# Element type of the dispatched-row buffer `dbuf` and of every DMA that fills, scatters into or reads it

A Trainium2 kernel in raw Bass, reviewed for correctness before it was run.

## The reference

~~~python
import numpy as np
import jax
import jax.numpy as jnp
def _softmax(x, axis=-1):
    return jax.nn.softmax(x, axis=axis)
def _gelu(x):
    return jax.nn.gelu(x, approximate=True)
def _silu(x):
    return jax.nn.silu(x)
def _sigmoid(x):
    return jax.nn.sigmoid(x)
def _layernorm(x, axis=-1, eps=1e-05):
    m = jnp.mean(x, axis=axis, keepdims=True)
    v = jnp.var(x, axis=axis, keepdims=True)
    return (x - m) / jnp.sqrt(v + eps)
def _scatter_add(tgt, idx, src, axis=0):
    return tgt.at[idx].add(src)
def _segment_sum(src, seg, n):
    return jax.ops.segment_sum(src, seg, n)
kernel_name = 'mk_vit_tower_postln_d1_tok_img768_r4_d5e3ba'
def setup_inputs(seed: int=0):
    np.random.seed(seed)
    _w = jnp.asarray
    def _rec_inputs():
        import jax
        import jax.numpy as jnp
        _rk = jax.random.key(seed)
        x = -0.000356955 + 1 * jax.random.normal(jax.random.fold_in(_rk, 1), (64, 3, 96, 96), jnp.float32)
        return x
    x = _rec_inputs()
    def _L0_tok_setup():
        import jax, jax.numpy as jnp
        import numpy as np
        IMAGE_SIZE = 224
        PATCH = 16
        HIDDEN = 192
        C = 3
        key = jax.random.key(seed)
        k1, k2, k3 = jax.random.split(key, 3)
        img = jax.random.normal(k1, (128, C, IMAGE_SIZE, IMAGE_SIZE), dtype=jnp.float32)
        d_in = C * PATCH * PATCH
        bound = 1.0 / np.sqrt(d_in)
        W = jax.random.uniform(k2, (HIDDEN, d_in), jnp.float32, -bound, bound)
        b = jax.random.uniform(k3, (HIDDEN,), jnp.float32, -bound, bound)
        return {'img': img, 'W': W, 'b': b}
    _L0_tok_all = _L0_tok_setup()
    _L0_tok_in = {k: v for k, v in _L0_tok_all.items() if k in ('W', 'b')}
    del _L0_tok_all
    def _L0_attn_setup():
        import jax, jax.numpy as jnp
        import numpy as np
        B, N, C, H = (4, 512, 192, 12)
        D = C // H
        SCALE = D ** (-0.5)
        key = jax.random.key(seed)
        k1, k2, k3 = jax.random.split(key, 3)
        x = jax.random.normal(k1, (B, N, C), dtype=jnp.float32)
        w_qkv = jax.random.normal(k2, (C, 3 * C), dtype=jnp.float32) * 0.02
        w_proj = jax.random.normal(k3, (C, C), dtype=jnp.float32) * 0.02
        b_proj = jnp.zeros((C,), dtype=jnp.float32)
        temperature = jnp.ones((H, 1, 1), dtype=jnp.float32) * 0.5
        return {'x': x, 'w_qkv': w_qkv, 'w_proj': w_proj, 'b_proj': b_proj, 'temperature': temperature}
    _L0_attn_all = _L0_attn_setup()
    _L0_attn_in = {k: v for k, v in _L0_attn_all.items() if k in ('w_qkv', 'w_proj', 'b_proj', 'temperature')}
    del _L0_attn_all
    def _L0_ffn_setup():
        import jax, jax.numpy as jnp
        import numpy as np
        D = 192
        I = 768
        E = 8
        K = 2
        LIMIT = 10.0
        VOCAB = 8192
        def _expert(xf, W1, W2, W3):
            gate = jnp.minimum(xf @ W1, LIMIT)
            up = jnp.clip(xf @ W3, -LIMIT, LIMIT)
            return jax.nn.silu(gate) * up @ W2
        key = jax.random.key(seed)
        ks = jax.random.split(key, 10)
        s = 0.02
        return {'x': jax.random.normal(ks[0], (1, 512, D), dtype=jnp.float32), 'input_ids': jax.random.randint(ks[1], (1, 512), 0, VOCAB, dtype=jnp.int64), 'gate_w': jax.random.normal(ks[2], (D, E), dtype=jnp.float32) * s, 'gate_bias': jnp.zeros((E,), dtype=jnp.float32), 'w1': jax.random.normal(ks[3], (E, D, I), dtype=jnp.float32) * s, 'w2': jax.random.normal(ks[4], (E, I, D), dtype=jnp.float32) * s, 'w3': jax.random.normal(ks[5], (E, D, I), dtype=jnp.float32) * s, 'w1s': jax.random.normal(ks[6], (D, I), dtype=jnp.float32) * s, 'w2s': jax.random.normal(ks[7], (I, D), dtype=jnp.float32) * s, 'w3s': jax.random.normal(ks[8], (D, I), dtype=jnp.float32) * s}
    _L0_ffn_all = _L0_ffn_setup()
    _L0_ffn_in = {k: v for k, v in _L0_ffn_all.items() if k in ('input_ids', 'gate_w', 'gate_bias', 'w1', 'w2', 'w3', 'w1s', 'w2s', 'w3s')}
    del _L0_ffn_all
    return {'x': x, 'L0_tok_W': _L0_tok_in['W'], 'L0_tok_b': _L0_tok_in['b'], 'L0_attn_w_qkv': _L0_attn_in['w_qkv'], 'L0_attn_w_proj': _L0_attn_in['w_proj'], 'L0_attn_b_proj': _L0_attn_in['b_proj'], 'L0_attn_temperature': _L0_attn_in['temperature'], 'L0_ffn_input_ids': _L0_ffn_in['input_ids'], 'L0_ffn_gate_w': _L0_ffn_in['gate_w'], 'L0_ffn_gate_bias': _L0_ffn_in['gate_bias'], 'L0_ffn_w1': _L0_ffn_in['w1'], 'L0_ffn_w2': _L0_ffn_in['w2'], 'L0_ffn_w3': _L0_ffn_in['w3'], 'L0_ffn_w1s': _L0_ffn_in['w1s'], 'L0_ffn_w2s': _L0_ffn_in['w2s'], 'L0_ffn_w3s': _L0_ffn_in['w3s']}
def reference(x, L0_tok_W, L0_tok_b, L0_attn_w_qkv, L0_attn_w_proj, L0_attn_b_proj, L0_attn_temperature, L0_ffn_input_ids, L0_ffn_gate_w, L0_ffn_gate_bias, L0_ffn_w1, L0_ffn_w2, L0_ffn_w3, L0_ffn_w1s, L0_ffn_w2s, L0_ffn_w3s):
    import jax
    import jax.numpy as jnp
    def _L0_tok_ref(img, W, b):
        import jax, jax.numpy as jnp
        import numpy as np
        IMAGE_SIZE = 224
        PATCH = 16
        HIDDEN = 192
        C = 3
        B, Cc, H, Wd = img.shape
        hp, wp = (H // PATCH, W // PATCH if False else Wd // PATCH)
        hp = H // PATCH
        x = img.reshape(B, Cc, hp, PATCH, wp, PATCH)
        x = x.transpose(0, 2, 4, 1, 3, 5)
        x = x.reshape(B, hp * wp, Cc * PATCH * PATCH)
        return jnp.einsum('bld,hd->blh', x, W) + b
    def _L0_attn_ref(x, w_qkv, w_proj, b_proj, temperature):
        import jax, jax.numpy as jnp
        import numpy as np
        B, N, C, H = (4, 512, 192, 12)
        D = C // H
        SCALE = D ** (-0.5)
        b, n, c = x.shape
        h, d = (H, c // H)
        qkv = (x @ w_qkv).reshape(b, n, 3, h, d)
        q, k, v = jnp.moveaxis(qkv, 2, 0)
        q = q.transpose(0, 2, 1, 3)
        k = k.transpose(0, 2, 1, 3)
        v = v.transpose(0, 2, 1, 3)
        attn = jnp.einsum('bhnd,bhmd->bhnm', q, k) * SCALE
        eye = jnp.eye(n, dtype=attn.dtype)
        attn = attn * (1.0 - temperature[None] * eye)
        attn = jax.nn.softmax(attn, axis=-1)
        out = jnp.einsum('bhnm,bhmd->bhnd', attn, v)
        out = out.transpose(0, 2, 1, 3).reshape(b, n, c)
        return out @ w_proj + b_proj
    def _L0_ffn_ref(x, input_ids, gate_w, gate_bias, w1, w2, w3, w1s, w2s, w3s):
        import jax, jax.numpy as jnp
        import numpy as np
        D = 192
        I = 768
        E = 8
        K = 2
        LIMIT = 10.0
        VOCAB = 8192
        def _expert(xf, W1, W2, W3):
            gate = jnp.minimum(xf @ W1, LIMIT)
            up = jnp.clip(xf @ W3, -LIMIT, LIMIT)
            return jax.nn.silu(gate) * up @ W2
        B, T, _ = x.shape
        flat = x.reshape(-1, D)
        N = flat.shape[0]
        scores = jnp.sqrt(jax.nn.softplus(flat @ gate_w))
        routed_scores = scores + gate_bias
        _, indices = jax.lax.top_k(routed_scores, K)
        weights = jnp.take_along_axis(scores, indices, axis=1)
        weights = weights / jnp.clip(weights.sum(axis=-1, keepdims=True), 1e-06)
        combine = jnp.zeros((N, E), dtype=weights.dtype)
        combine = combine.at[jnp.arange(N)[:, None], indices].add(weights)
        y = _expert(flat, w1s, w2s, w3s)
        gate_h = jnp.minimum(jnp.einsum('td,edi->eti', flat, w1), LIMIT)
        up_h = jnp.clip(jnp.einsum('td,edi->eti', flat, w3), -LIMIT, LIMIT)
        h = jax.nn.silu(gate_h) * up_h
        out_e = jnp.einsum('eti,eid->etd', h, w2)
        routed = jnp.einsum('etd,te->td', out_e, combine)
        return (y + routed).reshape(B, T, D)
    h = _L0_tok_ref(x, L0_tok_W, L0_tok_b)
    h = _layernorm(h + _L0_attn_ref(h, L0_attn_w_qkv, L0_attn_w_proj, L0_attn_b_proj, L0_attn_temperature), axis=-1)
    h = _layernorm(h + _L0_ffn_ref(h, L0_ffn_input_ids, L0_ffn_gate_w, L0_ffn_gate_bias, L0_ffn_w1, L0_ffn_w2, L0_ffn_w3, L0_ffn_w1s, L0_ffn_w2s, L0_ffn_w3s), axis=-1)
    return h
_drawn_inputs = setup_inputs
def setup_inputs(seed=0):
    import zlib
    import numpy as np
    out = dict(_drawn_inputs(seed))
    spreads = {'L0_attn_b_proj': (0.0, 0.1),
     'L0_attn_temperature': (0.5, 0.6),
     'L0_ffn_gate_bias': (0.0, 0.51)}
    factors = {'L0_attn_w_qkv': 4.354,
     'L0_attn_w_proj': 4.45,
     'L0_ffn_gate_w': 5.397,
     'L0_ffn_w1': 3.711,
     'L0_ffn_w2': 3.677,
     'L0_ffn_w3': 3.674,
     'L0_ffn_w1s': 3.535,
     'L0_ffn_w2s': 3.529,
     'L0_ffn_w3s': 3.521}
    for name, (base, spread) in spreads.items():
        noise = np.random.default_rng([zlib.crc32(name.encode()), seed]).standard_normal(out[name].shape)
        drawn = base * np.exp(spread * noise) if base else spread * noise
        out[name] = jnp.asarray(drawn.astype(out[name].dtype))
    for name, factor in factors.items():
        out[name] = (out[name] * factor).astype(out[name].dtype)
    return out
~~~

## The kernel before

This version produced NaN or inf:

~~~text
NonfiniteError: arena has 5 nan elements, 0.007398200757575758%
~~~

Parts that the change does not touch are left out, as marked.

~~~python
from contextlib import ExitStack
import numpy as np
import concourse.bass as bass
from concourse import mybir
ALU = mybir.AluOpType
ACT = mybir.ActivationFunctionType
AX = mybir.AxisListType
F32 = mybir.dt.float32
F16 = mybir.dt.float16
I32 = mybir.dt.int32
IMAGES, CHAN, SIDE, PATCH = 64, 3, 96, 16
GRID = SIDE // PATCH
N = GRID * GRID
TOKENS = IMAGES * N
D_IN = CHAN * PATCH * PATCH
C = 192
KI = D_IN // 128
HC = C // 2
HEADS, HD = 12, 16
HH = 3
TRIPLES = HEADS // HH
RT = 64 + HH * HD
ROWS = HH * N
G = 8
GT = G * N
GROUPS = IMAGES // G
TM = 96
GTILES = GT // TM
E, I = 8, 768
IC = I // 128
XT = 128
SHT = TOKENS // XT
RTILES = (2 * TOKENS + E * (XT - 1)) // XT
ALLT = SHT + RTILES
SH1 = 12
SCALE = HD ** -0.5
EPS = 1e-5
LIMIT = 10.0
SILU_LIMIT = LIMIT / (1.0 + float(np.exp(-LIMIT)))
BIG = 1e30
C1 = 128
C2 = C - C1
UPW = 2 * I
DNW = IC * C
STW = 2 * UPW + DNW
TAIL, MAIN, DOWN = 0, UPW, 2 * UPW
MAIN_LO, DOWN_LO = STW, STW + UPW
WF = STW + UPW + DNW
XS = 1024.0
HS = 256.0
WS = 2.0 ** 14
SILU_S, CLIP_HI, CLIP_LO, H_S, Y_S = range(5)
NSC = 5
ROUTE_G = 20
ROUTE_GS = 9
HX = 4 * C1
DX = HX + 16
HW = DX // 2
ROW_ID, ROW_W = HX // 2, HX // 2 + 1
# ... lines 60 to 65 left out
PAR, PAR_W = _columns([
    ("wtok", KI * C), ("wq", 2 * 2 * RT), ("wk", 2 * 2 * RT), ("wv", 2 * C), ("wproj", 2 * C),
    ("btok", 2), ("bproj", 2), ("wgate", 2 * E), ("temp", TRIPLES), ("gbias", E)])
TOK_W = PAR["wtok"][1]
WARM = 16
CON, CON_W = _columns([
    ("ident", 128), ("before", XT), ("eye", N), ("qmask", HH), ("omask", HH), ("rank8", E),
    ("rowid", SHT), ("padid", 1), ("steps", SHT), ("tileno", RTILES), ("upto", E * E), ("below", E * E)])
def build_program(nc, xT, params, consts, w_all, out, xbuf, xb16, dbuf, ybuf, rbuf):
    ctx = ExitStack()
    def sb(name, shape, dt=F32):
        return ctx.enter_context(nc.sbuf_tensor(name, shape, dt))
    def sem(name):
        return ctx.enter_context(nc.semaphore(name))
    with ctx:
        W16 = sb("W16", [128, (E + 1) * WF], F16)
        stage = sb("stage", [128, STW])
        mains = stage[:, MAIN:STW], W16[:, E * WF:(E + 1) * WF].bitcast(F32)[:, 0:UPW + DNW]
# ... lines 84 to 89 left out
        shc = sb("shc", [128, NSC])
        tile_w = sb("tile_w", [1, RTILES], I32)
        sct = sb("sct", [128, NSC, RTILES])
        ones = sb("ones", [128, 128])
        mhalf = sb("mhalf", [128, 3 * E])
# ... lines 95 to 97 left out
        rout = sb("rout", [TM, GTILES, 3, E])
        ones16 = sb("ones16", [128, XT], F16)
        before16 = sb("before16", [128, XT], F16)
        both = sb("both", [128, SHT * E], F16)
        pos = sb("pos", [XT, 2, SHT], I32)
        wgt = sb("wgt", [XT, 2, SHT])
        slot_raw = sb("slot", [XT, RTILES * 2])
        slot_ys = sb("slot_ys", [XT, RTILES])
        fnm = sb("fnm", [128, SHT])
        fstats = sb("fstats", [128, SHT, 6])
# ... lines 108 to 110 left out
        A_SIZES = [("xin", (128, KI, GT)), ("hT", (HC, 2, G, 64)), ("qblk", (RT, 2, G, ROWS)), ("kT", (RT, 2, 2, GT)),
# ... lines 112 to 117 left out
        B_FROM = sum(int(np.prod(dict(A_SIZES)[n][1:])) for n in ("xin", "hT", "qblk", "kT"))
        F_SIZES = [("xT16", 4 * XT), ("hhT1", I), ("sg", I), ("hhT0", I), ("up", I), ("hsp0", I), ("yy", 2 * C)]
        H_FROM = sum(n for _, n in F_SIZES)
        arena = sb("arena", [128, max(arena_w + HW, H_FROM + SHT * (HW + C))])
        def view(v, shape):
            if len(shape) == 1:
                return v
# ... lines 125 to 127 left out
        A = {}
        zero = arena[:, arena_w:arena_w + HW]
        for name, shape in A_SIZES:
            n = int(np.prod(shape[1:]))
            a_at[name] = at
            A[name] = view(arena[0:shape[0], at:at + n], shape[1:])
            at += n
        xin, hT, qblk, kT, h0b, vv, oT, tmask, h1T = (A[n] for n in ("xin", "hT", "qblk", "kT", "h0b", "vv", "oT",
                                                                     "tmask", "h1T"))
        S, PT = [A["S0"], A["S1"]], [A["PT0"], A["PT1"]]
        smax, ssum, h1g, stats, mv, veps, rstd, ntemp = (A[n] for n in ("smax", "ssum", "h1g", "stats", "mv", "veps",
                                                                        "rstd", "ntemp"))
        def over(name, offset, shape, dt=F32):
            n = int(np.prod(shape)) * (2 if dt == F16 else 4) // 4
            v = arena[:, a_at[name] + offset:a_at[name] + offset + n]
            return view(v.bitcast(F16) if dt == F16 else v, shape)
        f_at = dict(zip([n for n, _ in F_SIZES], np.cumsum([0] + [n for _, n in F_SIZES]).tolist()))
        def front(name, shape, dt=F32):
            at = f_at[name]
            v = arena[:, at:at + dict(F_SIZES)[name]]
            return view(v.bitcast(F16) if dt == F16 else v, shape)
        PSP = 1536
        xT16 = front("xT16", (2, 2, 2, XT), F16)
        sg, up = front("sg", (I,)), front("up", (I,))
        hsp = [front("hsp0", (2, 2, I // 2), F16), view(par[:, PSP:PSP + I].bitcast(F16), (2, 2, I // 2))]
        assert PSP + I <= PAR["wproj"][0]
        yy = front("yy", (2, C))
        hhT = [front(f"hhT{b}", (2, 2, IC // 2, XT), F16) for b in range(2)]
        h16_raw = arena[:, H_FROM:H_FROM + SHT * HW]
        h16 = view(h16_raw.bitcast(F16), (SHT, DX))
        h16_id = view(h16_raw.bitcast(I32), (SHT, HW))[:, :, ROW_ID]
        h16_w = view(h16_raw, (SHT, HW))[:, :, ROW_W]
        h16_pad = view(h16_raw, (SHT, HW))[:, :, ROW_W + 1:HW]
        h1 = acc = view(arena[:, H_FROM + SHT * HW:H_FROM + SHT * (HW + C)], (SHT, C))
        assert H_FROM <= B_FROM
        h16g = view(W16[0:TM, E * WF + 2 * (UPW + DNW):(E + 1) * WF], (GTILES, HX))
        slot = view(slot_raw[:, :], (RTILES, 2))
        slot16 = view(slot_raw[:, :].bitcast(F16), (RTILES, 4))
        assert 2 * WF == SHT * 2 * C * 2
        fin = view(W16[:, WF:3 * WF].bitcast(F32), (SHT, 2, C))
        SE = SHT * E
        def routing(at, *shape):
            return view(par[:, at:at + int(np.prod(shape))], shape)
        R3 = routing(0, SHT, 3, E)
        own_at = 3 * SE
        small_at = 9 * SE
        assert small_at + 3 * RTILES + 2 * SHT + 5 * E <= PSP and RTILES * E <= 3 * SE
        bank = [ctx.enter_context(nc.psum_tensor(f"bank{i}", [128, 512], F32)) for i in range(8)]
        wtotal = bank[5][:, 500:501]
        logits = bank[4][0:TM, 440:440 + GTILES * E]
        logits_last = bank[5][0:TM, 400:400 + GTILES * E]
        wtotal_last = bank[6][:, 256:257]
        def P(name):
            a, b = PAR[name]
            return par[:, a:b]
        def K(name):
            a, b = CON[name]
            return con[:, a:b]
        wtok = P("wtok").rearrange("p (c n) -> p c n", c=KI)
        wq = P("wq").rearrange("p (c t n) -> p c t n", c=2, t=2)
        wk = P("wk").rearrange("p (c t n) -> p c t n", c=2, t=2)
        wv = P("wv").rearrange("p (c n) -> p c n", c=2)
        wproj = P("wproj").rearrange("p (t n) -> p t n", t=2)
        wgate = P("wgate").rearrange("p (c n) -> p c n", c=2)
        ident = K("ident")
        s_wtok = sem("embedding_in")
        s_ones = sem("ones_made")
        s_par = sem("params_in")
# ... lines 196 to 254 left out
        s_mark = sem("second_choice_marked")
        s_scat = [sem(f"rows_dispatched{r}") for r in range(4)]
        s_xl = [sem(f"x_in{i}") for i in range(2)]
        s_ud = sem("up_done")
# ... lines 259 to 295 left out
        def tiles_from(eng, lo, hi, body):
# ... lines 297 to 299 left out
            if (hi - lo) // 2 > 0:
                with eng.Fori(0, (hi - lo) // 2) as it:
                    body(it * 2 + lo, 0)
                    body(it * 2 + (lo + 1), 1)
            if (hi - lo) % 2:
                body(hi - 1, 0)
        SH2 = SH1 + RTILES
        ZPART = RTILES // (GROUPS - 2)
        BATCHES = [(0, 6), (6, 12), (12, 18)]
        LATE = SHT - 2
        NORMS = [(0, 6), (6, 12), (12, LATE), (LATE, SHT)]
        RUNS = [(0, 0, 9), (0, 9, SHT), (1, 0, 9), (1, 9, SHT)]
        EMBED_AFTER = (1, 2, 4, 5, 6, 7)
        ROUTER_AFTER = (4, 5, 7)
        COUNT_AT = 4
        WEIGHTS_AT = COUNT_AT + 2
        STRAIGHT = SH1
        block = ctx.enter_context(nc.Block())
        @block.sync
        def _(sp):
            def load_group(g):
                sp.dma_start(xin, xT[:, :, bass.ds(g * GT, GT)].rearrange("c p n -> p c n")).then_inc(s_xin, 16)
            def load_main(e, odd):
                sp.dma_start(mains[odd], w_all[bass.ds(e, 1), :, MAIN:STW]
                             .rearrange("o p n -> p (o n)")).then_inc(s_wmain[odd], 16)
            def load_tail(e):
                sp.dma_start(stage[:, TAIL:MAIN], w_all[bass.ds(e, 1), :, TAIL:MAIN]
                             .rearrange("o p n -> p (o n)")).then_inc(s_wtail, 16)
            def zero_rows(tile, tiles):
                sp.dma_start(dbuf[bass.ds(tile * XT, tiles * XT), :].rearrange("(t p) n -> p t n", p=128),
                             zero.bitcast(F16).rearrange("p (o n) -> p o n", o=1).to_broadcast([128, tiles, DX])
                             ).then_inc(s_zfill, 16)
            def store_group(g):
                sp.wait_ge(s_h1, g * GTILES + GTILES)
                sp.dma_start(xbuf[bass.ds(g * GT, GT), :].rearrange("(t p) n -> p t n", p=TM),
                             h1g).then_inc(s_h1o, 16)
            def store_split(g):
                sp.wait_ge(s_h16, g + 1)
                sp.dma_start(xb16[bass.ds(g * GT, GT), :].rearrange("(t p) n -> p t n", p=TM),
                             h16g).then_inc(s_x16o, 16)
            def store_choice(g):
                sp.wait_ge(s_rc, g + 1)
                sp.dma_start(rbuf[bass.ds(g * GT, GT), :].rearrange("(t p) n -> p t n", p=TM),
                             rout[:, :, :, :].rearrange("p t w e -> p t (w e)")).then_inc(s_rco, 16)
            sp.dma_start(par[:, 0:TOK_W], params[:, 0:TOK_W]).then_inc(s_wtok, 16)
            load_group(0)
            sp.dma_start(par[:, TOK_W:PAR_W], params[:, TOK_W:PAR_W]).then_inc(s_par, 16)
            sp.dma_start(con[:, :], consts).then_inc(s_par, 16)
            load_main(0, 0)
            load_tail(0)
            sp.wait_ge(s_tok, 2)
            load_group(1)
            load_main(1, 1)
            sp.wait_ge(s_pad, 1)
            zero_rows(ZPART * (GROUPS - 2), RTILES - ZPART * (GROUPS - 2))
            def group(g, odd, load=True, choice=True, store=True, main=True):
                if load:
                    sp.wait_ge(s_tok, g * 2 + 4)
                    load_group(g + 2)
                wait_apart(sp, s_wlo, g * 2 + 1)
                load_tail(g + 1)
# ... lines 361 to 375 left out
            group(GROUPS - 2, 0, load=False)
            def turn_x(n, b, rows):
                if not (isinstance(n, int) and n < 2):
                    wait_apart(sp, s_ud, n * 4 - 4)
                sp.dma_start_transpose(xT16[:, b].rearrange("p z c n -> p (z c) n"), rows).then_inc(s_xl[b], 16)
            def shared_rows(n):
                return xb16[bass.ds(n * XT, XT), :]
            def turn_h(i, b):
                for q in range(2):
# ... lines 385 to 393 left out
            def load_split(q):
                lo, hi = BATCHES[q]
                sp.dma_start(h16[:, lo:hi, 0:HX], xb16[lo * XT:hi * XT, :].rearrange("(k p) n -> p k n", p=XT)
                             ).then_inc(s_x16in[q], 16)
            sp.wait_ge(s_tok, 2 * GROUPS)
            store_split(GROUPS - 2)
            sp.wait_ge(s_x16o, 16 * (GROUPS - 1))
            turn_x(0, 0, shared_rows(0))
            turn_x(1, 1, shared_rows(1))
            group(GROUPS - 1, 1, load=False, store=False, choice=False, main=False)
            store_group(GROUPS - 1)
            store_choice(GROUPS - 2)
            sp.wait_ge(s_h1o, 16 * GROUPS)
            sp.wait_ge(s_lgr, GROUPS)
            sp.wait_ge(s_pj, GROUPS * GTILES)
            load_split(0)
            load_split(1)
            turn_x(2, 0, shared_rows(2))
            turn_h(0, 0)
            store_split(GROUPS - 1)
            load_h1(0)
            turn_x(3, 1, shared_rows(3))
            turn_h(1, 1)
            sp.wait_ge(s_x16o, 16 * GROUPS)
            load_split(2)
            turn_x(4, 0, shared_rows(4))
            turn_h(2, 0)
            load_h1(1)
            turn_x(5, 1, shared_rows(5))
            turn_h(3, 1)
            load_h1(2)
            def next_x(skipped):
                def body(n, b):
                    turn_x(n, b, shared_rows(n - skipped))
                    turn_h(n - 2, b)
                return body
            def load_slots(t, b):
                turn_x(t + SH1, b, dbuf[bass.ds(t * XT, XT), 0:HX])
                sp.dma_start(slot16[:, bass.ds(t, 1), :], dbuf[bass.ds(t * XT, XT), HX:HX + 4]
                             .rearrange("p (o n) -> p o n", o=1)).then_inc(s_sl[b], 16)
            def next_slots(n, b):
                load_slots(n - SH1, b)
                turn_h(n - 2, b)
            tiles_from(sp, 6, SH1, next_x(0))
            turn_h(SH1 - 2, SH1 % 2)
            for (c, lo, hi), done in zip(RUNS, s_scat):
                sp.wait_ge(done, 16 * (hi - lo))
            load_slots(0, SH1 % 2)
            tiles_from(sp, SH1 + 1, SH2, next_slots)
            tiles_from(sp, SH2, ALLT, next_x(RTILES))
            for i in range(ALLT - 2, ALLT):
                turn_h(i, i % 2)
            for q, (lo, hi) in enumerate(NORMS):
                if hi < SHT:
                    sp.wait_ge(s_fn, q + 1)
                else:
                    sp.wait_ge(s_fnl, 1)
                sp.dma_start(out[lo * XT:hi * XT, :].rearrange("(k p) n -> p k n", p=XT),
                             acc[:, lo:hi, :]).then_inc(s_fo, 16)
            sp.wait_ge(s_fo, 16 * len(NORMS))
        @block.tensor
        def _(pe):
            def embed(g, mt):
                def wait():
                    if mt == 0:
                        pe.wait_ge(s_xin, g * 16 + 16)
                    if not first(g):
                        pe.wait_ge(s_v, g * 2)
                def chunk(c):
# ... lines 463 to 590 left out
            def U(i, b, off):
                wait_apart(pe, s_xl[b], x_landed(i, b))
                for n in range(2):
                    for k in range(2):
# ... lines 595 to 598 left out
                        for z, (lo, tail, at) in enumerate(parts):
                            m = pe.matmul(bank[2 * k + n][:, 0:I // 2], xT16[:, b, lo, tail, :],
                                          W16[:, bass.ds(off + at + col, I // 2)],
                                          start=(z == 0), stop=(z == len(parts) - 1))
                        m.then_inc(s_ud, 1)
            def D(i, b, off, summing=False):
# ... lines 605 to 610 left out
                for ic in range(IC):
                    for z, (lo, at) in enumerate(((0, DOWN), (0, DOWN_LO), (1, DOWN))):
                        m = pe.matmul(bank[6][:, 0:C], hhT[b][:, ic // 3, lo, ic % 3, :], W16[:, bass.ds(off + at + ic * C, C)],
                                      start=(ic == 0 and z == 0), stop=(ic == IC - 1 and z == 2))
                m.then_inc(s_yd, 1)
            def shared(i):
                return 0
            def expert_of(i):
                return pe.value_load(tile_w[0:1, bass.ds(i - SH1, 1)], min_val=0, max_val=E * WF)
            def step(i, b, prev, cur, counting=False, summing=False):
                cur = cur(i)
# ... lines 622 to 667 left out
            for i in range(1, COUNT_AT + 2):
                step(i, i % 2, shared, shared, counting=(i == COUNT_AT), summing=(i == COUNT_AT + 1))
            tiles_from(pe, COUNT_AT + 2, SH1, lambda i, b: step(i, b, shared, shared))
            pe.wait_ge(s_pos, 2)
            pe.wait_ge(s_wlo, 2 * (E + 1))
            for i in (SH1, SH1 + 1):
                step(i, i % 2, shared, expert_of)
            tiles_from(pe, SH1 + 2, SH2, lambda i, b: step(i, b, expert_of, expert_of))
            for i in (SH2, SH2 + 1):
                step(i, i % 2, expert_of, shared)
# ... lines 678 to 682 left out
        def _(act):
            AC = nc.scalar
# ... lines 685 to 734 left out
            def weights_hi(e, odd, parts=(0, 1)):
                wait_apart(act, s_ws, e + 1)
                for part in parts:
                    a, b, staged = ((MAIN, STW, mains[odd]), (TAIL, MAIN, stage[:, TAIL:MAIN]))[part]
                    AC.activation(W16[:, bass.ds(e * WF + a, b - a)], staged, ACT.Copy,
                                  scale=wscale[:, 0:1]).then_inc(s_whi, 1)
            def weights_squares(e, odd):
                if isinstance(e, int) and e == E:
                    act.wait_ge(s_wlo, 2 * E)
                wait_apart(act, s_wtail, e * 16 + 16)
                AC.activation(W16[:, bass.ds(e * WF + TAIL, UPW)], stage[:, TAIL:MAIN], ACT.Square,
                              accum_out=wsq[:, 1:2]).then_inc(s_wm, 1)
                wait_apart(act, s_wmain[odd], e * 8 + 16 - 8 * odd)
                AC.activation(W16[:, bass.ds(e * WF + MAIN, UPW + DNW)], mains[odd], ACT.Square,
                              accum_out=wsq[:, 0:1]).then_inc(s_wm, 1)
            def group(g, odd, start=False, last=False):
# ... lines 751 to 772 left out
            def scale(i, c):
                if isinstance(i, int) and (i < SH1 or i >= SH2):
                    return shc[:, c:c + 1]
                return sct[:, c, bass.ds(i - SH1, 1)]
            def silu(i, col):
                for n in range(2):
# ... lines 779 to 790 left out
            def y_out(i, b, reused=True):
                if reused:
                    act.wait_ge(s_yo[b], (i - (SH1 + b)) * 8)
                act.wait_ge(s_wy, i - (SH1 - 1))
                wait_apart(act, s_yd, i + 1)
                AC.activation(yy[:, b, :], bank[6][:, 0:C], ACT.Copy,
                              scale=slot_ys[:, bass.ds(i - SH1, 1)]).then_inc(s_y, 1)
            def final_norm(q):
                lo, hi = NORMS[q]
# ... lines 800 to 832 left out
            weights_hi(E, 0)
            tiles_from(act, WEIGHTS_AT, SH1, lambda i, b: step(i, b, False))
            act.wait_ge(s_pos, 2)
            for i in range(SH1, SH1 + 4):
# ... lines 837 to 851 left out
        def _(dve):
            V = nc.vector
# ... lines 854 to 919 left out
            def choice(g):
# ... lines 921 to 927 left out
                cube = lambda i: rl[:, i, :].rearrange("p (t e) -> p t e", t=GTILES)
                over_t = lambda v: v.rearrange("p (o e) -> p o e", o=1).to_broadcast([TM, GTILES, E])
                over_e = lambda v: v.rearrange("p (t o) -> p t o", o=1).to_broadcast([TM, GTILES, E])
                dve.wait_ge(s_lgr, g + 1)
                dve.wait_ge(s_ra, g * 3 + 3)
# ... lines 933 to 985 left out
            def weights_scale(e, total):
# ... lines 987 to 993 left out
                dve.wait_ge(s_wst, e * 4 + 3)
                V.tensor_copy(rscale[:, bass.ds(e, 1)], wstat[:, 2:3])
                V.reciprocal(wstat[:, 3:4], wstat[:, 2:3]).then_inc(s_wst, 1)
                dve.wait_ge(s_wst, e * 4 + 4)
                V.tensor_scalar(wscale[:, 0:1], wstat[:, 3:4], WS, None, ALU.mult).then_inc(s_ws, 1)
            def weights_lo_main(e, odd):
                dve.wait_ge(s_whi, e * 2 + 1)
                V.scalar_tensor_tensor(out=W16[:, bass.ds(e * WF + STW, UPW + DNW)], in0=mains[odd],
                                       scalar=wscale[:, 0:1], in1=W16[:, bass.ds(e * WF + MAIN, UPW + DNW)],
                                       op0=ALU.mult, op1=ALU.subtract).then_inc(s_wlo, 1)
            def weights_lo_tail(e):
                dve.wait_ge(s_whi, e * 2 + 2)
                tail = W16[C2:128, bass.ds(e * WF + TAIL, UPW)]
                V.scalar_tensor_tensor(out=tail, in0=stage[C2:128, TAIL:MAIN], scalar=wscale[C2:128, 0:1], in1=tail,
                                       op0=ALU.mult, op1=ALU.subtract).then_inc(s_wlo, 1)
# ... lines 1009 to 1037 left out
            def scale(i, c):
                return sct[:, c, bass.ds(i - SH1, 1)]
            def h_lo(i, b, col):
                for q in range(2):
# ... lines 1042 to 1055 left out
            def y_add(i, t):
                dve.wait_ge(s_yd, i + 1)
                V.scalar_tensor_tensor(out=acc[:, bass.ds(t, 1), :].rearrange("p o n -> p (o n)"), in0=bank[6][:, 0:C],
                                       scalar=shc[:, Y_S:Y_S + 1],
                                       in1=h1[:, bass.ds(t, 1), 0:C].rearrange("p o n -> p (o n)"),
                                       op0=ALU.mult, op1=ALU.add).then_inc(s_y, 1)
            def step(i, b, cur, aside=None):
# ... lines 1063 to 1093 left out
            cube = lambda i: routing(3 * SE + i * SE, SHT, E)
            over_k = lambda v: v.rearrange("p (o e) -> p o e", o=1).to_broadcast([XT, SHT, E])
            chosen = [R3[:, :, c, :] for c in range(2)]
            score = R3[:, :, 2, :]
# ... lines 1098 to 1103 left out
            def positions():
                dve.wait_ge(s_cnt, 1)
                rows = routing(3 * SE, SHT + 1, E)
                V.tensor_copy(rows.rearrange("p k e -> p (k e)"), bank[7][:, 2 * XT:2 * XT + SE + E]).then_inc(s_cntr, 1)
                dve.wait_ge(s_cntr, 1)
                count = rows[:, SHT, :]
                ge, sq = cube(2).rearrange("p k e -> p (k e)").rearrange("p (e s) -> p e s", e=E), routing(3 * SE + 3 * SE, E, E)
                link(V.tensor_tensor(ge, count.rearrange("p (e o) -> p e o", o=1).to_broadcast([XT, E, SHT]),
                                     K("steps").rearrange("p (o s) -> p o s", o=1).to_broadcast([XT, E, SHT]), ALU.is_gt))
                link(V.tensor_reduce(nt, ge, AX.X, ALU.add))
                link(V.tensor_tensor(sq, nt.rearrange("p (o f) -> p o f", o=1).to_broadcast([XT, E, E]),
                                     K("below").rearrange("p (e f) -> p e f", e=E), ALU.mult))
                link(V.tensor_reduce(base, sq, AX.X, ALU.add))
                link(V.tensor_tensor(rows[:, 0:SHT, :], rows[:, 0:SHT, :], over_k(base), ALU.add))
                for c in range(2):
                    link(V.tensor_tensor(cube(2 + c), chosen[c], rows[:, 0:SHT, :], ALU.mult), wait=(c == 1))
                for c in range(2):
                    link(V.tensor_reduce(posf[c], cube(2 + c), AX.X, ALU.add), wait=(c == 1))
# ... lines 1122 to 1124 left out
            def tile_tables():
                sq = routing(3 * SE + 3 * SE, E, E)
                link(V.tensor_tensor(sq, nt.rearrange("p (o f) -> p o f", o=1).to_broadcast([XT, E, E]),
                                     K("upto").rearrange("p (e f) -> p e f", e=E), ALU.mult))
                link(V.tensor_reduce(ends, sq, AX.X, ALU.add))
                own, hot = routing(own_at, RTILES, E), routing(own_at + RTILES * E, RTILES, E)
                idx, r, q = (routing(small_at + 3 * E + 2 * SHT + i * RTILES, RTILES) for i in range(3))
                over = lambda v: v.rearrange("p (o e) -> p o e", o=1).to_broadcast([XT, RTILES, E])
                per = lambda v: v.rearrange("p (t o) -> p t o", o=1).to_broadcast([XT, RTILES, E])
                link(V.tensor_tensor(own, over(ends), per(K("tileno")), ALU.is_le))
                link(V.tensor_reduce(idx, own, AX.X, ALU.add))
# ... lines 1136 to 1158 left out
            CLIPS = shc[:, CLIP_HI:CLIP_HI + 1], shc[:, CLIP_LO:CLIP_LO + 1]
# ... lines 1160 to 1191 left out
            dve.wait_ge(s_pos, 2)
            for i in (SH1, SH1 + 1):
                step(i, i % 2, True)
                y_add(i - 2, i - 2)
            tiles_from(dve, SH1 + 2, SH2, lambda i, b: step(i, b, True))
            def finish(q):
                lo, hi = NORMS[q]
                rows = acc[:, lo:hi, :]
                if hi < SHT:
                    dve.wait_ge(s_y01, q + 1)
                    V.tensor_tensor(rows, rows, fin[:, lo:hi, 0, :], ALU.add).then_inc(s_fa, 1)
                    dve.wait_ge(s_fa, q + 1)
                else:
# ... lines 1205 to 1224 left out
            for i in range(SH2, ALLT):
                step(i, i % 2, False)
                if i > SH2 + 1:
                    y_add(i - 2, i - 2 - RTILES)
            finish(0)
            dve.wait_ge(s_hy, 1)
# ... lines 1231 to 1240 left out
        def _(pool):
            PO = nc.gpsimd
            PO.memset(ones[:, :], 1.0).then_inc(s_ones, 1)
            for v, x in ((hT[:, :, :, N:64], 0.0), (kT, 0.0), (S[0][:, :, N:64], 0.0), (S[1][:, :, N:64], 0.0),
                         (zero, 0.0), (ones16[:, :], 1.0), (phalf[:, :], 0.5), (mhalf[:, :], -0.5)):
                m = PO.memset(v, x)
            m.then_inc(s_zero, 1)
            pool.wait_ge(s_zero, 1)
            pool.wait_ge(s_par, 32)
            PO.tensor_copy(zero.bitcast(I32)[:, ROW_ID:ROW_ID + 1], K("padid")).then_inc(s_pad, 1)
            def h0b_out(g):
                before = None if first(g) else pool.compute_val(g * GTILES)
# ... lines 1253 to 1262 left out
            def normalise(g, h):
                pool.wait_ge(s_sr, g * 2 + h + 1)
                s = S[h][:, :, 0:N]
                PO.tensor_tensor(s, s, ssum[:, h, :].rearrange("p (s o) -> p s o", o=1).to_broadcast([ROWS, 16, N]),
                                 ALU.mult).then_inc(s_pn[h], 1)
            def scores_sqrt(g):
# ... lines 1269 to 1282 left out
                    scores_sqrt(g - 1)
                pool.wait_ge(s_var, g + 1)
                PO.tensor_tensor(rstd, veps, mhalf[0:TM, 0:GTILES], ALU.pow).then_inc(s_rstd, 1)
                if not last:
                    h0b_out(g + 1)
                split_rows(g)
            h0b_out(0)
            group(0, start=True)
            group(1)
            with pool.Fori(2, GROUPS - 1) as g:
                group(g)
            group(GROUPS - 1, last=True)
            scores_sqrt(GROUPS - 1)
            pool.wait_ge(s_rc, GROUPS)
            PO.dma_start(rbuf[(GROUPS - 1) * GT:TOKENS, :].rearrange("(t p) n -> p t n", p=TM),
                         rout[:, :, :, :].rearrange("p t w e -> p t (w e)")).then_inc(s_rlast, 16)
            pool.wait_ge(s_rlast, 16)
            pool.wait_ge(s_rco, 16 * (GROUPS - 1))
            pool.wait_ge(s_pj, GROUPS * GTILES)
            PO.dma_start(R3.rearrange("p k w e -> p k (w e)"),
                         rbuf.rearrange("(k p) n -> p k n", p=XT)).then_inc(s_rin, 16)
            for q in range(3):
                pool.wait_ge(s_x16in[q], 16)
            pool.wait_ge(s_zfill, 16 * (GROUPS - 1))
            pool.wait_ge(s_wgt, 1)
            pool.wait_ge(s_pos, 1)
            def dispatch(r):
                c, lo, hi = RUNS[r]
                for k in range(lo, hi):
                    PO.indirect_dma_start(dbuf[:, :], bass.IndirectOffsetOnAxis(ap=pos[:, c, k:k + 1], axis=0),
                                          h16[:, k, :], None).then_inc(s_scat[r], 16)
            def second_choice(r):
                c, lo, hi = RUNS[r]
                pool.wait_ge(s_scat[r], 16 * (hi - lo))
                PO.tensor_scalar(h16_id[:, lo:hi], K("rowid")[:, lo:hi], 1.0, None, ALU.add).then_inc(s_mark, 1)
                PO.tensor_copy(h16_w[:, lo:hi], wgt[:, 1, lo:hi]).then_inc(s_mark, 1)
                pool.wait_ge(s_mark, 2 * r + 2)
            dispatch(0)
            dispatch(1)
            second_choice(0)
            dispatch(2)
            second_choice(1)
            dispatch(3)
            def store_slots(t):
                if t > 0:
                    pool.wait_ge(s_yo[(t - 1) % 2], 16 * ((t - 1) // 2 + 1))
                pool.wait_ge(s_y, SH1 + t + 1)
                PO.indirect_dma_start(ybuf[:, :], bass.IndirectOffsetOnAxis(ap=slot[:, t, 0:1].bitcast(I32), axis=0),
                                      yy[:, t % 2, :], None).then_inc(s_yo[t % 2], 16)
            pool.wait_ge(s_pos, 2)
            for t in range(RTILES):
                pool.wait_ge(s_sl[(SH1 + t) % 2], 16 * (t // 2 + 1))
                PO.tensor_tensor(slot_ys[:, t:t + 1], slot[:, t, 1:2], sct[:, Y_S, t:t + 1],
                                 ALU.mult).then_inc(s_wy, 1)
                if t > 0:
                    store_slots(t - 1)
            store_slots(RTILES - 1)
            def add_chosen(lo, hi, signal):
                PO.tensor_tensor(fin[:, lo:hi, 0, :], fin[:, lo:hi, 0, :], fin[:, lo:hi, 1, :],
                                 ALU.add).then_inc(signal, 1)
            def final_rstd(q):
# ... lines 1344 to 1346 left out
            for b in range(2):
                pool.wait_ge(s_yo[b], 16 * ((RTILES + 1 - b) // 2))
            for q in (2, 0, 1):
                lo, hi = BATCHES[q]
# ... lines 1351 to 1362 left out
            for q in range(len(NORMS)):
                final_rstd(q)
def _pack(columns, width, rows, fields):
    out = np.zeros((rows, width), np.float32)
    for name, v in fields.items():
        a, b = columns[name]
# ... lines 1369 to 1378 left out
def kernel(x, L0_tok_W, L0_tok_b, L0_attn_w_qkv, L0_attn_w_proj, L0_attn_b_proj, L0_attn_temperature,
# ... lines 1380 to 1403 left out
    consts = _pack(CON, CON_W, 128, {
        "ident": np.eye(128, dtype=np.float32),
        "before": np.triu(np.ones((XT, XT), np.float32), 1),
        "eye": np.tile(np.eye(N, dtype=np.float32), (HH, 1)),
        "qmask": own * np.float32(SCALE),
        "omask": own,
        "rowid": 2.0 * (np.arange(SHT, dtype=np.float32)[None, :] * XT + np.arange(XT, dtype=np.float32)[:, None]),
        "padid": 2.0 * TOKENS + np.arange(XT, dtype=np.float32)[:, None],
        "rank8": np.broadcast_to(np.arange(E, 0, -1, dtype=np.float32), (128, E)),
        "steps": np.broadcast_to(np.arange(SHT, dtype=np.float32) * XT, (128, SHT)),
        "tileno": np.broadcast_to(np.arange(RTILES, dtype=np.float32), (128, RTILES)),
        "upto": np.broadcast_to(np.tril(np.ones((E, E), np.float32)).reshape(-1), (128, E * E)),
        "below": np.broadcast_to(np.tril(np.full((E, E), XT, np.float32), -1).reshape(-1), (128, E * E)),
    })
    w1 = np.concatenate([f(L0_ffn_w1s)[None], f(L0_ffn_w1)])
    w3 = np.concatenate([f(L0_ffn_w3s)[None], f(L0_ffn_w3)])
    w2 = np.concatenate([f(L0_ffn_w2s)[None], f(L0_ffn_w2)])
    w_up = np.concatenate([w1, w3], 2)
    tail = np.concatenate([w_up[:, C1:], w_up[:, C1:]], 1)
    down = w2.reshape(E + 1, IC, 128, C).transpose(0, 2, 1, 3).reshape(E + 1, 128, DNW)
    arrays = {
        "xT": patches.reshape(KI, 128, TOKENS), "params": params, "consts": consts,
        "w_all": np.concatenate([tail, w_up[:, :C1], down], 2)}
    arrays = {n: np.ascontiguousarray(a) for n, a in arrays.items()}
    nc = bacc.Bacc("TRN2", target_bir_lowering=False, num_devices=1)
    aps = {n: nc.dram_tensor(n, a.shape, F32, kind="ExternalInput").ap() for n, a in arrays.items()}
    out = nc.dram_tensor("out", (TOKENS, C), F32, kind="ExternalOutput").ap()
    rows = RTILES * XT
    xbuf = nc.dram_tensor("xbuf", (TOKENS, C), F32, kind="Internal").ap()
    xb16 = nc.dram_tensor("xb16", (TOKENS, HX), F16, kind="Internal").ap()
    dbuf = nc.dram_tensor("dbuf", (rows, DX), F16, kind="Internal").ap()
    ybuf = nc.dram_tensor("ybuf", (2 * TOKENS + XT, C), F32, kind="Internal").ap()
    rbuf = nc.dram_tensor("rbuf", (TOKENS, 3 * E), F32, kind="Internal").ap()
    build_program(nc, **aps, out=out, xbuf=xbuf, xb16=xb16, dbuf=dbuf, ybuf=ybuf, rbuf=rbuf)
    r = run_bass_kernel_spmd(nc, [arrays], core_ids=[0])
    return r.results[0]["out"].reshape(IMAGES, N, C)
~~~

## The change

Each row dispatched to an expert carries 512 fp16 activations, an int32 row id, an fp32 weight and padding. The scratch buffer `dbuf` becomes fp32, so the id and weight travel as whole words instead of pairs of fp16 halves, whose bits can look like NaN. The zero fill, the scatter and the slot load now use fp32 views of the same bytes. Only the transposing load looks at the activation part as fp16.

~~~diff
--- before.py
+++ after.py
@@ -161,9 +161,8 @@
         h1 = acc = view(arena[:, H_FROM + SHT * HW:H_FROM + SHT * (HW + C)], (SHT, C))
         assert H_FROM <= B_FROM
         h16g = view(W16[0:TM, E * WF + 2 * (UPW + DNW):(E + 1) * WF], (GTILES, HX))
         slot = view(slot_raw[:, :], (RTILES, 2))
-        slot16 = view(slot_raw[:, :].bitcast(F16), (RTILES, 4))
         assert 2 * WF == SHT * 2 * C * 2
         fin = view(W16[:, WF:3 * WF].bitcast(F32), (SHT, 2, C))
         SE = SHT * E
         def routing(at, *shape):
@@ -326,9 +325,9 @@
                 sp.dma_start(stage[:, TAIL:MAIN], w_all[bass.ds(e, 1), :, TAIL:MAIN]
                              .rearrange("o p n -> p (o n)")).then_inc(s_wtail, 16)
             def zero_rows(tile, tiles):
                 sp.dma_start(dbuf[bass.ds(tile * XT, tiles * XT), :].rearrange("(t p) n -> p t n", p=128),
-                             zero.bitcast(F16).rearrange("p (o n) -> p o n", o=1).to_broadcast([128, tiles, DX])
+                             zero.rearrange("p (o n) -> p o n", o=1).to_broadcast([128, tiles, HW])
                              ).then_inc(s_zfill, 16)
             def store_group(g):
                 sp.wait_ge(s_h1, g * GTILES + GTILES)
                 sp.dma_start(xbuf[bass.ds(g * GT, GT), :].rearrange("(t p) n -> p t n", p=TM),
@@ -427,10 +426,10 @@
                     turn_x(n, b, shared_rows(n - skipped))
                     turn_h(n - 2, b)
                 return body
             def load_slots(t, b):
-                turn_x(t + SH1, b, dbuf[bass.ds(t * XT, XT), 0:HX])
-                sp.dma_start(slot16[:, bass.ds(t, 1), :], dbuf[bass.ds(t * XT, XT), HX:HX + 4]
+                turn_x(t + SH1, b, dbuf[bass.ds(t * XT, XT), 0:HX // 2].bitcast(F16))
+                sp.dma_start(slot[:, bass.ds(t, 1), :], dbuf[bass.ds(t * XT, XT), ROW_ID:ROW_W + 1]
                              .rearrange("p (o n) -> p o n", o=1)).then_inc(s_sl[b], 16)
             def next_slots(n, b):
                 load_slots(n - SH1, b)
                 turn_h(n - 2, b)
@@ -1309,9 +1308,9 @@
             def dispatch(r):
                 c, lo, hi = RUNS[r]
                 for k in range(lo, hi):
                     PO.indirect_dma_start(dbuf[:, :], bass.IndirectOffsetOnAxis(ap=pos[:, c, k:k + 1], axis=0),
-                                          h16[:, k, :], None).then_inc(s_scat[r], 16)
+                                          h16_raw[:, k * HW:(k + 1) * HW], None).then_inc(s_scat[r], 16)
             def second_choice(r):
                 c, lo, hi = RUNS[r]
                 pool.wait_ge(s_scat[r], 16 * (hi - lo))
                 PO.tensor_scalar(h16_id[:, lo:hi], K("rowid")[:, lo:hi], 1.0, None, ALU.add).then_inc(s_mark, 1)
@@ -1430,9 +1429,9 @@
     out = nc.dram_tensor("out", (TOKENS, C), F32, kind="ExternalOutput").ap()
     rows = RTILES * XT
     xbuf = nc.dram_tensor("xbuf", (TOKENS, C), F32, kind="Internal").ap()
     xb16 = nc.dram_tensor("xb16", (TOKENS, HX), F16, kind="Internal").ap()
-    dbuf = nc.dram_tensor("dbuf", (rows, DX), F16, kind="Internal").ap()
+    dbuf = nc.dram_tensor("dbuf", (rows, HW), F32, kind="Internal").ap()
     ybuf = nc.dram_tensor("ybuf", (2 * TOKENS + XT, C), F32, kind="Internal").ap()
     rbuf = nc.dram_tensor("rbuf", (TOKENS, 3 * E), F32, kind="Internal").ap()
     build_program(nc, **aps, out=out, xbuf=xbuf, xb16=xb16, dbuf=dbuf, ybuf=ybuf, rbuf=rbuf)
     r = run_bass_kernel_spmd(nc, [arrays], core_ids=[0])
~~~

## The check

The check is the build for the chip, then a run in the instruction-level simulator with its race detector on. The run must end, and the outputs must be finite and agree with the reference within bounds. The ways it can end:

A. it passes
B. a data race: two accesses to the same memory (SBUF, PSUM or DRAM) that nothing orders, a PSUM bank conflict among them
C. a semaphore race: a wait that different increments can meet, or an increment or clear that is not ordered with a wait and can change what the wait sees
D. deadlock or hang: instructions wait on each other for ever, whether the build finds the cycle, the simulator stops, or the run times out
E. NaN or inf turns up in an output or on the way
F. wrong values: finite, but they differ from the reference by more than the check allows
G. a read of memory that was never written or still holds another tile's data, or an access out of bounds
H. the build refuses the kernel: no space, an operand or instruction that the hardware rules do not allow, or a check of the builder such as low-precision accumulation
I. the chip stops the program with an error

## The review, before the run

**What the old failure was.** The message gives 5 / 0.00007398 = 67584 elements, which is 128 × 528, or 128 × `DX`. That matches one `h16[:, k, :]` source of `dispatch`. The low half of an fp32 weight has all five fp16 exponent bits set about once in 32, so roughly 4 of 128 rows should show a NaN.

**NaN under the new view.** Columns 0..255 are pairs of fp16, and the high half supplies the fp32 exponent. All eight exponent bits are set only if the fp16 exponent is 31, so finite fp16 pairs are finite fp32 words. Ids reach at most 2·2304 + 127 = 4735, a subnormal that a same-dtype copy keeps. The weight is a true fp32. The old `slot16` load had the same defect and is fixed too.

**Shapes.**
- `HX` = 512, `DX` = 528, `HW` = 264, `ROW_ID` = 256, `ROW_W` = 257.
- The scatter source `h16_raw[:, k * HW:(k + 1) * HW]` is [128, 264], equal to a `dbuf` row. The bytes match the old `h16[:, k, :]`.
- The zero fill broadcasts [128, 264] to [128, tiles, 264]. `zero` holds `padid` at `ROW_ID` and 0.0 in the weight word.
- The slot load moves columns 256:258 into `slot[:, t, :]`, which is [128, 1, 2] on both sides.
- No DMA changes dtype. The Trainium skill's DMA page allows casts only from GpSimd, so this matters for the SP loads.

**Transposing load, the least trusted place.** `dbuf[bass.ds(t * XT, XT), 0:HX // 2].bitcast(F16)` should give [128, 512] with row pitch 528 and unit inner step, as before. It is 2-byte, as the transpose requires. Tile 0 is static. Most later tiles have a register offset, and the bitcast must scale that offset by 2 as well as the pitch. The other size-changing bitcasts shown are on static SBUF views. If dynamic or DRAM views are refused, the build stops; if the offset is not scaled, later tiles read wrong rows.

**Initialisation and order of `dbuf`.** `RTILES` = 43 and `ZPART` = 7, so the counts fit six fills of 7 tiles plus `zero_rows(42, 1)`. Pool waits `s_zfill` for 16·7 before scattering. SP waits for all four `s_scat` semaphores, 16·9 each, before `load_slots(0, ...)`. The first-choice rows are not rewritten until `s_scat[r]` is full, and `s_mark` ≥ 2r+2 precedes the next dispatch of those rows. Scatter rows are meant to be unique.

**Slots.** `s_sl[b]` rises by 16 per tile of that parity, and Pool waits for 16·(t//2+1), so the counts match. Ordering is weaker. Load t+2 is gated through `s_ud`, which proves U(t) ran but not that slot load t landed, so both can be outstanding on one semaphore. The data columns are distinct. This is unchanged by the edit, but the old run stopped at the first scatter and may not have exercised it.

**Output rows.** `yy` reuse waits for `s_yo[b]` ≥ 16·(t//2), the store of t−2. Pool also waits for store t−1 before store t, so repeated pad rows in `ybuf` are ordered. Real ids are 2·token + choice and cover 0..4607, the range the final sum needs. `slot[:, t, 0:1].bitcast(I32)` recovers the id bits intact.

**Buffers and numerics.** No SBUF size changes, PSUM is untouched, and `dbuf` has the same byte size. `slot16` is used only in the replaced line among those shown. Arithmetic does not change. The expert phase, the final sums and the last norms still lie beyond the earlier stopping point, which leaves room for an older fault.

Closed: source NaNs, row pitch, zero fill, scatter shape, slot layout. Open: the dynamic bitcast, and the code after dispatch that the old run never validated.

A 0.60, B 0.07, C 0.06, D 0.03, E 0.04, F 0.08, G 0.03, H 0.08, I 0.01

Forecast: A

## The result

The version failed with a semaphore race.

~~~text
SemaphoreRace: SP (I-446) increments semaphore 187:slots_in0 from 16 to 32 and is not ordered after Pool (I-5657)'s wait for it >= 16, which can be met by SP (I-397) (incremented it to 16) and also by this update: on hardware the wait may pass after either.
~~~

## The repair

A later version passed the same check. Against the failing version:

~~~diff
--- before.py
+++ after.py
@@ -422,18 +422,20 @@
             turn_h(3, 1)
             load_h1(2)
             def next_x(skipped):
                 def body(n, b):
                     turn_x(n, b, shared_rows(n - skipped))
                     turn_h(n - 2, b)
                 return body
             def load_slots(t, b):
                 turn_x(t + SH1, b, dbuf[bass.ds(t * XT, XT), 0:HX // 2].bitcast(F16))
+                if not (isinstance(t, int) and t < 2):
+                    wait_apart(sp, s_wy, t - 1)
                 sp.dma_start(slot[:, bass.ds(t, 1), :], dbuf[bass.ds(t * XT, XT), ROW_ID:ROW_W + 1]
                              .rearrange("p (o n) -> p o n", o=1)).then_inc(s_sl[b], 16)
             def next_slots(n, b):
                 load_slots(n - SH1, b)
                 turn_h(n - 2, b)
             tiles_from(sp, 6, SH1, next_x(0))
             turn_h(SH1 - 2, SH1 % 2)
             for (c, lo, hi), done in zip(RUNS, s_scat):
                 sp.wait_ge(done, 16 * (hi - lo))
~~~

## Why

**The fault.** `load_slots` ends with a DMA that raises `s_sl[b]` by 16. Slot loads of one parity share that semaphore, and no line shown makes SP hold load t until Pool has finished waiting for load t−2. The message's `slots_in0` is `s_sl[0]`.

**Counting it out.** `load_slots(0, SH1 % 2)` uses parity 0, because `SH1` is 12. It takes the semaphore from 0 to 16, which is the message's I-397. The next load on parity 0 is t = 2, in the body for n = 14. It takes the semaphore from 16 to 32, which is I-446.

The lines of `tiles_from` that would settle the parity of an odd start are left out. Pool's index `(SH1 + t) % 2` and the passing repair both agree with this count.

On Pool, `pool.wait_ge(s_sl[(SH1 + t) % 2], 16 * (t // 2 + 1))` asks for 16 at t = 0. That is the wait I-5657.

**What stands between the two increments on SP.**
- For n = 13 there are `turn_x(13)`, slot load 1 and `turn_h(11, 1)`.
- For n = 14 there is `turn_x(14)`, whose wait is `s_ud` ≥ 14·4 − 4 = 52. That means four matmul groups for each of tiles 0 to 12.

In `U`, PE waits for `s_xl[b]`, the transposed load. No printed line of `U` waits for the slot load or for Pool. Part of `turn_h` is left out, but the checker found no order through it either.

SP may therefore issue load 2 while Pool's wait for 16 is still pending. The 16 counts of load 2 can then help to meet a wait meant for load 0. The totals are right; what is missing is an order between the wait and the next increment.

**Why it appeared now.** The edit left both the semaphore and its gating alone. SP waits for all four `s_scat` semaphores before `load_slots(0, ...)`. The earlier NaN report fits a scatter source: 67584 elements is 128 × `DX`. If it arose there, that run ended before any slot load. The earlier message names no instruction, so this rests on the arithmetic.

**The repair.** The two added lines are the whole difference:

- `if not (isinstance(t, int) and t < 2):`
- `wait_apart(sp, s_wy, t - 1)`

Pool raises `s_wy` by 1 per tile, on the `tensor_tensor` that follows the `s_sl` wait in its program. So `s_wy` ≥ t − 1 means that the products of tiles 0 to t−2 are done, and hence that the wait for tile t−2 has passed. That is the previous tile on the same semaphore.

For t = 2 the requirement is `s_wy` ≥ 1, which puts the increment from 16 to 32 after I-5657. For t = 3 it is 2, which protects `s_sl[1]` in the same way. The last load, t = 42, needs 41 of the 43 increments.

Loads 0 and 1 need no gate, because each is the first on its semaphore.

This is a cure. At most one slot load per semaphore is now awaited at a time, so a wait can be met only by its own load. The later version passed the same check, so the new wait also closes no cycle.

**Not settled.** The message names only the first pair. The left-out parts of the PE and ACT steps may have ordered some later trips already. The body of `wait_apart` is not printed.

## On a chip

It could do harm on a chip. The Trainium skill's page "DMA: Bandwidth & Descriptors" says that a DMA's completion count is made up of separate increments from up to 16 engines, and that two DMAs in flight on one semaphore have let a wait pass with partitions still stale on trn2. Here Pool could then compute `slot_ys` from an unlanded weight or scatter with an unlanded id; this kernel was not run on a chip.

## The review in hindsight

The review named the cause but chose another letter, giving C 0.06. It wrote: "Load t+2 is gated through `s_ud`, which proves U(t) ran but not that slot load t landed, so both can be outstanding on one semaphore." That is the fault.

The next step went wrong: "The data columns are distinct." Distinct destinations rule out an overwrite, but say nothing about which DMA's increments meet Pool's wait for 16. The earlier "so the counts match" compared only totals.

It then marked the point as "unchanged by the edit", adding that the old run "may not have exercised it". Its closing line rightly left open "the code after dispatch that the old run never validated". SP waits for every `s_scat` before `load_slots(0, ...)`, so with the old stop at the scatter that code includes every slot load, and the named weakness deserved more than 0.06.

The contrast was in the printed code. The transposed load has a way back to SP, since PE waits for `s_xl`, raises `s_ud`, and `turn_x` waits for `s_ud`. The slot load had no such direct way: Pool raised `s_wy` after its wait, and no SP line shown waited for it.

The place it trusted least, the dynamic `bitcast` on `dbuf`, is unchanged in the version that passed.

## What to carry to other kernels

When two DMAs of a loop share a semaphore, the consumer waits for each in turn and the issuing engine does not wait until the first has landed, matching totals are not enough: check what keeps the second from being issued before the consumer's wait for the first has passed. One way is a signal raised after that wait and waited for by the issuing engine, separately for each semaphore; a signal that covers a neighbouring load need not cover this one. Distinct destinations do not excuse the sharing. When a change removes an early stop, treat all code behind that stop as never checked, even where the change does not touch it.
